# A change to a kernel

A Trainium2 kernel in raw Bass. Each change is traced through the code before it is run; then its result is given, and at the end why.

## The inputs

From the reference program:

~~~python
kernel_name = 'mk_adaln_d2_jaxref_r8_ba14d4'
~~~

The reference program's inputs, by name, type and shape:

~~~text
L0_attn_x: float32 [32, 256, 128]
L0_attn_Wq: float32 [128, 128]
L0_attn_Wk: float32 [128, 128]
L0_attn_Wv: float32 [128, 128]
L0_attn_Wo: float32 [128, 128]
L0_attn_ln_g: float32 [128]
L0_attn_ln_b: float32 [128]
L0_attn_head_scales: float32 [8]
L0_attn_head_dirs: float32 [8, 3]
L0_ffn_gate_w: bfloat16 [32, 128]
L0_ffn_bias: float32 [32]
L0_ffn_W1: bfloat16 [32, 128, 64]
L0_ffn_W3: bfloat16 [32, 128, 64]
L0_ffn_W2: bfloat16 [32, 64, 128]
L0_ffn_sw1: bfloat16 [64, 128]
L0_ffn_sw3: bfloat16 [64, 128]
L0_ffn_sw2: bfloat16 [128, 64]
L0_c: float32 [32, 128]
L0_wmod: float32 [128, 768]
L1_attn_Wk: float32 [128, 128]
L1_attn_bk: float32 [128]
L1_attn_Wq: float32 [128, 128]
L1_attn_bq: float32 [128]
L1_attn_Wv: float32 [128, 128]
L1_attn_bv: float32 [128]
L1_attn_Wbeta: float32 [16, 128]
L1_attn_bbeta: float32 [16]
L1_attn_conv_k: float32 [128, 4]
L1_attn_conv_q: float32 [128, 4]
L1_attn_conv_v: float32 [128, 4]
L1_attn_rms_w: float32 [8]
L1_attn_Wout: float32 [128, 128]
L1_attn_bout: float32 [128]
L1_ffn_norm_scale: float32 [128]
L1_ffn_w_router: float32 [8, 128]
L1_ffn_w_up: float32 [8, 704, 128]
L1_ffn_w_down: float32 [8, 128, 352]
L1_c: float32 [32, 128]
L1_wmod: float32 [128, 768]
~~~

## The kernel

This version passes the check below. Parts that the changes do not touch are left out, as marked.

~~~python
from contextlib import ExitStack
import numpy as np
import concourse.bass as bass
from concourse import mybir
F32 = mybir.dt.float32
BF16 = mybir.dt.bfloat16
U32 = mybir.dt.uint32
ALU = mybir.AluOpType
ACT = mybir.ActivationFunctionType
AX = mybir.AxisListType
B, T, D = 32, 256, 128
N = B * T
LN_EPS = 1e-5
RMS_EPS = 1e-6
CH = 512
NCH = N // CH
BPC = CH // T
H0, DH0 = 8, 16
GROUPS, PER = 2, 4
SLOT = 32
KB = T // SLOT
NEG = -1e30
SCALE0 = 1.0 / DH0 ** 0.5
GEO_D = 3
# ... lines 25 to 30 left out
def constants():
    p = np.arange(128)
    quad, slot = p // SLOT, p % SLOT
# ... lines 34 to 36 left out
    f["mean"] = np.full((128, 128), 1.0 / 128)
    half = DH0 // 2
    inv = (1.0 / np.float32(10000.0) ** (np.arange(0, DH0, 2, dtype=np.float32) / np.float32(DH0))).astype(np.float32)
    freqs = np.outer(np.arange(T, dtype=np.float32), inv).astype(np.float32).astype(np.float64)
    cos, sin = np.zeros((128, T)), np.zeros((128, T))
    for i in range(128):
        cos[i] = np.cos(freqs[:, i % half])
        sin[i] = np.sin(freqs[:, i % half]) * (-1 if i % DH0 < half else 1)
# ... lines 45 to 52 stand in the diff
    f["by_head"] = (p % H1)[:, None] == np.arange(H1)[None, :]
    m = np.arange(SLOT)
    for half in range(2):
        f[f"head_sum{half}"] = (h[:, None] == (m % H1)[None, :]) & (m // H1 == half)[None, :]
    f["less_own"] = -1.0 * (p[:, None] % DH1 == np.arange(DH1)[None, :])
    t = np.arange(1, T + 1, dtype=np.float64)
    f["step"] = np.broadcast_to(t, (128, T))
    at = 128 * np.arange(T // 128)[None, :] + p[:, None] + 1.0
# ... lines 61 to 64 left out
    f["row_no"] = p[:, None]
    f["tile_no"] = np.broadcast_to(np.arange(N // 128, dtype=np.float64), (128, N // 128))
    f["past"] = N + p[:, None]
    tile, choice = np.meshgrid(np.arange(N // 128), np.arange(K1), indexing="ij")
    f["choice_row"] = 128.0 * (tile + choice * (N // 128) + 1.0).reshape(1, -1) + p[:, None]
    f = {k: np.ascontiguousarray(v, dtype=np.float32) for k, v in f.items()}
    b = {}
    b["spread_bf"] = (p % (2 * SLOT) < SLOT)[:, None] & (slot[:, None] == slot[None, :])
# ... lines 73 to 78 stand in the diff
    at, out = 0, {}
    for k, v in tables.items():
        out[k] = (at, at + v.shape[1])
        at += v.shape[1]
    return out, at
class Named(dict):
    def __getattr__(self, name):
# ... lines 86 to 88 left out
class Scope(ExitStack):
# ... lines 90 to 92 left out
    def sb(self, name, shape, dt=F32):
        return self.enter_context(self.nc.sbuf_tensor(f"{self.name}_{name}", shape, dt))
    def ps(self, name, shape=(128, 512), dt=F32):
        return self.enter_context(self.nc.psum_tensor(f"{self.name}_{name}", list(shape), dt))
    def sems(self, names, tag=""):
        made = {n: self.nc.alloc_semaphore(f"{self.name}_{n}{tag}") for n in names.split()}
        self.taken += made.values()
        return Named(made)
# ... lines 101 to 112 left out
def refine_roots(nc, dve, y, t, v, made, at):
    if at:
        dve.wait_ge(made, at)
    nc.vector.scalar_tensor_tensor(t, y, Rstd.CUBE, y, ALU.mult, ALU.mult).then_inc(made, 1)
    dve.wait_ge(made, at + 1)
    nc.vector.tensor_tensor(t, t, v, ALU.mult).then_inc(made, 1)
    dve.wait_ge(made, at + 2)
    nc.vector.scalar_tensor_tensor(t, t, -1.25 / Rstd.CUBE, t, ALU.add, ALU.mult).then_inc(made, 1)
    dve.wait_ge(made, at + 3)
    nc.vector.scalar_tensor_tensor(y, t, 1.875, y, ALU.add, ALU.mult).then_inc(made, 1)
    dve.wait_ge(made, at + 4)
    nc.vector.scalar_tensor_tensor(t, y, -0.5, y, ALU.mult, ALU.mult).then_inc(made, 1)
# ... lines 125 to 129 left out
def load_phase(nc, dram, g):
# ... lines 131 to 133 left out
    with Scope(nc, "load") as s:
        rows = s.sb("rows", [128, 4, PAR, TILES, D])
        unit = s.sb("unit", [128, PAR, TILES, D])
# ... lines 137 to 162 left out
        both = range(PAR)
# ... lines 164 to 245 left out
        def _(act):
            def modulate(i):
                for par in both:
# ... lines 249 to 252 left out
                    for j in range(BPC):
                        b = batch(i, par, j)
                        last = nc.scalar.activation(h[:, i % 3, par, j * T:(j + 1) * T], channel[par][:, j * T:(j + 1) * T],
                                                    ACT.Identity, scale=g.mod[:, 0, 1, bass.ds(b, 1)],
                                                    bias=g.mod[:, 0, 0, bass.ds(b, 1)])
                    last.then_inc(k[par].modulated, 1)
            def norm2(i):
                run = i + 1
                act.wait_ge(c.shift, run + 1)
                for par in both:
# ... lines 263 to 265 left out
                    for r in range(TILES):
                        j = SIDE + par * TILES + r
                        last = nc.scalar.activation(unit2[:, par, r, :], token[par][:, 128 * r:128 * r + 128], ACT.Identity,
                                                    scale=y[:, run % 2, j:j + 1], bias=shift[:, run % 2, j:j + 1])
                    last.then_inc(k[par].unit2, 1)
            def affine(i):
                for par in both:
                    act.wait_ge(k[par].by_channel2, i + 1)
                    nc.scalar.activation(g.xnT[:, cols(i, par)], channel2[par][:, :], ACT.Identity,
                                         scale=ln[:, 0:1], bias=ln[:, 1:2]).then_inc(k[par].xn, 1)
# ... lines 276 to 369 left out
        def _(pool):
            def norm(i, run, first):
                pool.wait_ge(c.shift, run + 1)
                for par in both:
# ... lines 374 to 376 left out
                    for r in range(TILES):
                        j = first + par * TILES + r
                        last = nc.gpsimd.tensor_scalar(unit[:, par, r, :], rows[:, i % 4, par, r, :], y[:, run % 2, j:j + 1],
                                                       shift[:, run % 2, j:j + 1], ALU.mult, ALU.add)
                    last.then_inc(k[par].unit, 1)
            norm(0, 0, 0)
            norm(1, 0, SIDE)
            for i in range(0, LAST - 1):
                norm(i + 2, i + 1, 0)
UNITS = (((6, 0, 256), (7, 256, 256)), ((4, 0, 192), (5, 192, 192), (0, 384, 64), (1, 448, 64)), ((2, 0, 128), (3, 128, 128)))
# ... lines 387 to 401 stand in the diff
        tk = s.sb("tk", [128, 2, T])
        q = s.sb("q", [128, 2, T])
        kk = s.sb("k", [128, 2, T])
# ... lines 405 to 420 stand in the diff
        aoT = s.sb("aoT", [128, KB, PAIRS, DH0])
        ao = s.sb("ao", [128, T])
        gated = s.sb("gated", [128, T])
# ... lines 424 to 440 stand in the diff
            sp.dma_start(dirs[:, :, :], dram["dirs"]).then_inc(k.w_in, 16)
            sp.dma_start(wo[:, :], dram["wo"]).then_inc(k.w_in, 16)
            sp.dma_start(hs[:, :], dram["hs"]).then_inc(k.w_in, 16)
        @block.tensor
        def _(pe):
            pe.wait_ge(k.w_in, 64)
# ... lines 447 to 453 stand in the diff
                if b > 2:
                    pe.wait_ge(k.gated, b - 2)
                project(k_wide_ps[:, 0:T], 2, b)
                project(k_wide_ps[:, T:2 * T], 3, b).then_inc(k.k_made, 1)
            def front_geo(b, par):
                if b == 0:
                    pe.wait_ge(k.signed, 2)
                pe.wait_ge(k.tq, b + 1)
                pe.wait_ge(k.q_ready, b + 1)
                nc.tensor.matmul(q_rows_ps[:, 0:T], dirs[:, 0, :], q[:, par, :], start=True, stop=True)
# ... lines 464 to 481 stand in the diff
                        rows = slice(HALF * gr, HALF * gr + HALF)
                        two = S[:, gr, c - size:c + size].rearrange("p (n j) -> p n j", n=2)
                        nc.tensor.matmul(two[:, :, size - 2 * SLOT:size], g.t("spread_bf")[rows, :],
                                         g.t("mask_pair")[rows, :].rearrange("p (n j) -> p n j", n=2),
                                         start=n == odd[0][0], stop=False, skip_group_check=True, tile_position=(HALF * gr, 0))
                for n, c, size in UNITS[u]:
                    for gr in both:
                        rows = slice(HALF * gr, HALF * gr + HALF)
                        seen = SLOT * (n + 1) if n in TRIMMED else size
# ... lines 491 to 504 stand in the diff
                pe.wait_ge(k.v_diag, GROUPS * (b + 1))
                pe.wait_ge(k.out_turned, b)
# ... lines 507 to 520 stand in the diff
            scores(0, 0, 0)
            scores(0, 0, 1)
            for b in range(B):
                par = b % 2
                more = b + 1 < B
# ... lines 526 to 599 stand in the diff
            def front_qk(b):
                dve.wait_ge(k.q_ready, b)
                dve.wait_ge(k.q_made, b + 1)
                nc.vector.tensor_tensor(tq[:, :, :].rearrange("p s t -> p (s t)"), q_rows_ps[:, :], g.t("rope"), ALU.mult)\
                    .then_inc(k.tq, 1)
                dve.wait_ge(k.k_ready, b)
                dve.wait_ge(k.k_made, b + 1)
                nc.vector.tensor_tensor(tk[:, :, :].rearrange("p s t -> p (s t)"), k_wide_ps[:, :], g.t("rope"), ALU.mult)\
                    .then_inc(k.tk, 1)
            def front_v(b):
# ... lines 610 to 651 stand in the diff
                nc.vector.transpose(oT[:, :].rearrange("p o n i -> p (o n i)"), O[:, :, :].rearrange("p o t -> p (o t)"))\
                    .then_inc(k.out_turned, 1)
            def reciprocals(b):
                dve.wait_ge(k.out_turned, b + 1)
                nc.vector.reciprocal(coef[:, :, :].rearrange("p o n -> p (o n)"), oT[:, :, :, DH0].rearrange("p o n -> p (o n)"))\
                    .then_inc(k.recip, 1)
            def turn_mixed(b):
                dve.wait_ge(k.combined, b + 1)
                dve.wait_ge(k.out_made, b)
                nc.vector.transpose(ao[:, :], aoT[:, :, :, :].rearrange("p n o d -> p (n o d)")).then_inc(k.mixed_turned, 1)
            nc.vector.memset(v_diag[:, :, :, :, :], 0.0).then_inc(k.cleared, 1)
# ... lines 663 to 714 stand in the diff
        @block.gpsimd
        def _(pool):
            def diagonal(out, rows, mask, heads, size):
                return nc.gpsimd.tensor_tensor(out, rows[:, :, None, :].to_broadcast([128, KB, heads, size]),
                                               mask[:, None, :, None].to_broadcast([128, KB, heads, size]), ALU.mult)
            def combine(b):
                pool.wait_ge(k.recip, b + 1)
                nc.gpsimd.tensor_tensor(coef[:, :, :], coef[:, :, :],
                                        share[:, :, :].rearrange("p o s -> p (o s)")[:, :, None].to_broadcast([128, 2 * PAIRS, KB]),
                                        ALU.mult).then_inc(k.coef, 1)
                pool.wait_ge(k.coef, b + 1)
                pool.wait_ge(k.combined, b)
                nc.gpsimd.tensor_tensor(scaled[:, :, :, :].rearrange("p o n d -> p (o n) d"),
                                        oT[:, :, :, 0:DH0].rearrange("p o n d -> p (o n) d"),
                                        coef[:, :, :].rearrange("p o n -> p (o n)")[:, :, None].to_broadcast([128, 2 * PAIRS * KB, DH0]),
                                        ALU.mult).then_inc(k.scaled, 1)
                pool.wait_ge(k.scaled, b + 1)
                if b > 0:
                    pool.wait_ge(k.mixed_turned, b)
                kinds = scaled[:, :, :, :].rearrange("p (o s) n d -> p o s n d", s=2)
                nc.gpsimd.tensor_tensor(aoT[:, :, :, :].rearrange("p n o d -> p o n d"), kinds[:, :, 0], kinds[:, :, 1], ALU.add)\
                    .then_inc(k.combined, 1)
            def add_turned(b, par):
                pool.wait_ge(k.tq, b + 1)
                if b > 1:
                    pool.wait_ge(k.rows_made, b - 1)
                    pool.wait_ge(k.q_diag, b - 1)
                nc.gpsimd.tensor_tensor(q[:, par], tq[:, 0], tq[:, 1], ALU.add).then_inc(k.q_ready, 1)
# ... lines 743 to 751 stand in the diff
                pool.wait_ge(k.geo_weighed, b)
                for gr in both:
                    diagonal(v_diag[:, gr, :, :, 0:DH0], v_rows[:, :, gr, :], g.t("own_in_pair"), 2, DH0).then_inc(k.v_diag, 1)
            def spread_queries(b, par):
# ... lines 756 to 810 stand in the diff
class Chain:
    def __init__(self, eng, sem, per, it):
        self.eng, self.sem, self.per, self.it, self.n = eng, sem, per, it, 0
    def __call__(self, ins, wait=True):
        ins.then_inc(self.sem, 1)
        self.n += 1
        assert self.n <= self.per
# ... lines 818 to 822 left out
ROW = D + E0
def route_phase(nc, dram, g):
    SIDE = PAR * TILES
    CHOICES = SIDE * K0
# ... lines 827 to 830 left out
    with Scope(nc, "route") as s:
        gate_w = s.sb("gate_w", [128, E0], BF16)
        gate_wf = s.sb("gate_wf", [128, E0])
        bias = s.sb("bias", [128, E0])
        iota = s.sb("iota", [128, CAP], BF16)
        before = s.sb("before", [128, 128], BF16)
        ones = s.sb("ones", [128, 128], BF16)
# ... lines 838 to 840 left out
        unit = s.sb("unit", [128, PAR * CH])
# ... lines 842 to 846 left out
        rows = s.sb("rows", [128, 2, SIDE, ROW])
        score = s.sb("score", [128, 2, SIDE, E0])
# ... lines 849 to 860 left out
        own = s.sb("own", [128, SIDE, K0, E0])
        slot = s.sb("slot", [128, CHOICES])
        off = s.sb("off", [128, CHOICES, CAP], BF16)
        by_slot = s.sb("by_slot", [128, CHOICES, CAP], BF16)
# ... lines 865 to 877 left out
        pair = lambda i: bass.ds(i * (PAR * CH), PAR * CH)
# ... lines 879 to 965 left out
        def _(act):
# ... lines 967 to 970 left out
            def modulate(i):
                act.wait_ge(c.unit, i + 1)
                for j in range(PAR * BPC):
                    b = i * (PAR * BPC) + j
                    last = nc.scalar.activation(g.xnT[:, bass.ds(b * T, T)], unit[:, j * T:(j + 1) * T], ACT.Identity,
                                                scale=g.mod[:, 0, 4, bass.ds(b, 1)], bias=g.mod[:, 0, 3, bass.ds(b, 1)])
# ... lines 977 to 988 left out
            def weigh(i):
                at = i % 2
# ... lines 991 to 1038 left out
            nc.vector.tensor_copy(before[:, :], g.t("before")).then_inc(c.consts, 1)
            nc.vector.tensor_copy(ones[:, :], g.t("ones")).then_inc(c.consts, 1)
# ... lines 1041 to 1137 left out
def experts_phase(nc, dram, g):
    LAST = E0 // PAR - 1
    AHEAD = 8
    with Scope(nc, "exp") as s:
# ... lines 1142 to 1145 left out
        rows = s.sb("rows", [128, E0 * ROW])
# ... lines 1147 to 1152 left out
        turned = s.ps("turned")
# ... lines 1154 to 1180 left out
        def _(pe):
            def turn(i):
# ... lines 1183 to 1188 left out
            def make_up(i):
# ... lines 1190 to 1192 left out
                for half in range(2):
                    for par in range(PAR):
                        at = (half * PAR + par) * 128
# ... lines 1196 to 1285 left out
def project_phase(nc, dram, g):
# ... lines 1287 to 1291 left out
    with Scope(nc, "proj") as s:
# ... lines 1293 to 1295 left out
        bias = s.sb("bias", [128, 4])
# ... lines 1297 to 1315 left out
        front = [s.ps(f"front{par}") for par in range(PAR)]
        made = [s.ps(f"made{n}") for n in range(4)]
# ... lines 1318 to 1327 left out
        both = range(PAR)
# ... lines 1329 to 1333 left out
        def unit(i, par):
            return g.vT[:, cols(i, par)].rearrange("p (r c) -> p r c", c=D)
# ... lines 1336 to 1728 left out
def delta_phase(nc, dram, g):
    COLS = B * DH1
    HALF = B // 2
# ... lines 1732 to 1734 left out
    QUAD = 4
# ... lines 1736 to 1738 left out
    AHEAD = 3
# ... lines 1740 to 1744 left out
        A = s.sb("A", [128, 8, COLS])
# ... lines 1746 to 2020 left out
def mix_phase(nc, dram, g):
# ... lines 2022 to 2032 left out
    with Scope(nc, "mix") as s:
# ... lines 2034 to 2047 left out
        unit = s.sb("unit", [128, PAR, TILES, D])
        h4 = s.sb("h4", [128, PAR, CH])
        rows = s.sb("rows", [128, 2, PAR, TILES, K1, ROW1])
        ids = s.sb("ids", [128, N // 128, K1], U32)
        slot = s.sb("slot", [128, N // 128 * K1], U32)
# ... lines 2053 to 2062 left out
        before = s.sb("before", [128, 128], BF16)
        ones = s.sb("ones", [128, 128], BF16)
        score = s.sb("score", [128, SIDE, E1])
# ... lines 2066 to 2076 left out
        own = s.sb("own", [128, SIDE, K1, E1])
# ... lines 2078 to 2080 left out
        front = [s.ps(f"front{par}") for par in range(PAR)]
# ... lines 2082 to 2094 left out
        both = range(PAR)
# ... lines 2096 to 2322 left out
            nc.vector.tensor_copy(before[:, :], g.t("before")).then_inc(c.consts, 1)
            nc.vector.tensor_copy(ones[:, :], g.t("ones")).then_inc(c.consts, 1)
# ... lines 2325 to 2460 left out
                table(nc.vector.tensor_tensor_scan(ends[:, :], g.t("ones")[:, 0:E1], used[:, :], 0.0, ALU.mult, ALU.add), wait=False)
# ... lines 2462 to 2501 left out
        def _(pool):
# ... lines 2503 to 2515 left out
            def send(i):
# ... lines 2517 to 2528 left out
                for par in both:
                    pool.wait_ge(k[par].rows_read, i + 1)
                    for j in range(TILES):
                        for n in range(K1):
                            at = (first + par * TILES + j) * K1 + n
# ... lines 2534 to 2542 left out
def ffn_phase(nc, dram, g):
    P = len(HC)
    RING = 16
    AHEAD = 2
    BEHIND = 2
    WIDE = P * 128
    with Scope(nc, "ffn") as s:
# ... lines 2550 to 2561 left out
        def _(sp):
            for n in range(TILES1):
                row = nc.sync.value_load(g.tile_row[0:1, n:n + 1], min_val=0, max_val=E1 * CAP1 + (E1 - 1) * 128)
# ... lines 2565 to 2576 left out
        def _(pe):
            def turn(n):
# ... lines 2579 to 2677 left out
def combine_phase(nc, dram, g, out):
    DEEP = 4
    with Scope(nc, "comb") as s:
        rows = s.sb("rows", [128, DEEP, K1, TILES, D])
# ... lines 2682 to 2701 left out
        def _(pe):
            def turn(c):
# ... lines 2704 to 2734 left out
        def _(dve):
            def add(c):
                dve.wait_ge(rows_in[c % DEEP], 32 * (c // DEEP + 1))
                if c > 1:
                    dve.wait_ge(k.turned, c - 1)
                nc.vector.tensor_tensor(mixed[:, c % 2], rows[:, c % DEEP, 0], rows[:, c % DEEP, 1], ALU.add).then_inc(k.mixed, 1)
            def gate(c):
                dve.wait_ge(k.turned, c + 1)
# ... lines 2743 to 2757 left out
def launch_arrays(inputs):
# ... lines 2759 to 2767 left out
    out["ln"] = np.stack([a["L0_attn_ln_g"], a["L0_attn_ln_b"]], 1)
    def packed(w):
        return w.reshape((GROUPS, PER, DH0) + w.shape[1:]).swapaxes(0, 1).reshape(w.shape)
    half = DH0 // 2
    turn = np.concatenate([np.arange(half, DH0), np.arange(half)])
    turned = lambda w: w.reshape(H0, DH0, D)[:, turn].reshape(D, D)
    wq, wk, wv = (a[f"L0_attn_W{n}"] for n in "qkv")
# ... lines 2775 to 2791 stand in the diff
    out["sw13"] = np.stack([a["L0_ffn_sw1"].T, a["L0_ffn_sw3"].T], 1)
    out["sw2"] = a["L0_ffn_sw2"].T
    out["w13"] = np.concatenate([a["L0_ffn_W1"], a["L0_ffn_W3"]], 2).transpose(1, 0, 2)
    out["w2"] = a["L0_ffn_W2"].transpose(1, 0, 2)
    out["w1_qkv"] = np.stack([a[f"L1_attn_W{n}"].T for n in "kqv"], 1)
    out["w_beta"] = a["L1_attn_Wbeta"].T
    out["b1"] = np.stack([a[f"L1_attn_b{n}"] for n in "kqv"] + [np.repeat(a["L1_attn_bbeta"], DH1)], 1)
    out["taps"] = np.stack([a[f"L1_attn_conv_{n}"] for n in "kqv"], 1)
    out["v_taps"] = a["L1_attn_conv_v"].T.reshape(1, -1)
    at = np.arange(D)
# ... lines 2802 to 2810 left out
def build(nc, dram, out):
# ... lines 2812 to 2814 left out
    with ExitStack() as ctx:
# ... lines 2816 to 2818 left out
        def t(name):
            if name in cols:
                return g.tab[:, cols[name][0]:cols[name][1]]
            return g.tab_bf[:, cols_bf[name][0]:cols_bf[name][1]]
        g.t = t
        g.mod = ctx.enter_context(nc.sbuf_tensor("mod", [128, 2, 6, B], F32))
# ... lines 2825 to 2827 left out
        g.rows = nc.dram_tensor("rows", (N + CAP, ROW), F32, kind="Internal").ap()
# ... lines 2829 to 2842 left out
        g.bT = rates.enter_context(nc.sbuf_tensor("bT", [128, N], F32))
# ... lines 2844 to 2849 left out
        g.tile_row = ctx.enter_context(nc.sbuf_tensor("tile_row", [128, TILES1], mybir.dt.int32))
# ... lines 2851 to 2866 left out
~~~

## The check

Each version is built for the chip and then run in the instruction-level simulator with its race detector on. The run must end, and the outputs must be finite and agree with the reference within bounds. A version can fail by a data race, a semaphore race, a deadlock, NaN or inf, wrong values, a read of memory that it has not written, or a refusal by the build. The simulator fills memory that was never written with NaN and refuses most reads of bytes that still belong to an earlier tile.

## Change 1, to the kernel above

~~~diff
--- before.py
+++ after.py
@@ -45,8 +45,14 @@
     f["rope"] = np.concatenate([cos, sin], axis=1)
     f["own_in_pair"] = (quad % 2)[:, None] == np.arange(2)[None, :]
     f["own_scaled"] = SCALE0 * ((p // DH0 % PER)[:, None] == np.arange(PER)[None, :])
-    f["scan_start"] = np.where(slot < GROUPS, 1.0, -3e38)[:, None]
-    f["mask_own"] = np.where(slot[:, None] < np.arange(SLOT)[None, :], NEG, 0.0)
+    row = p % (2 * SLOT)
+    rate, bound = row < PER, (row >= PER) & (row < 3 * PER)
+    f["scan_start"] = np.where(rate, 1.0, -3e38)[:, None]
+    f["scan_cap"] = np.broadcast_to(np.where(rate, 1.0, 3e38)[:, None], (128, T))
+    f["row_cap"] = np.where(rate, 3e38, 0.0)[:, None]
+    f["rate_row"], f["bound_row"] = rate[:, None], bound[:, None]
+    head = np.where(rate, row, np.where(bound, (row - PER) // 2, -1))
+    f["own_row"] = head[:, None] == np.arange(PER)[None, :]
     h = p // DH1
     f["same_head"] = h[:, None] == h[None, :]
     f["to_head"] = h[:, None] == (p % H1)[None, :]
@@ -73,6 +79,7 @@
     late = slot[:, None] < np.arange(2 * SLOT)[None, :]
     own, none = np.where(late, NEG, 0.0), np.zeros((128, SLOT))
     b["mask_pair"] = np.concatenate([own, none, own[:, 0:SLOT]], axis=1)
+    b["mask_turned"] = np.tile(np.where(slot[:, None] > np.arange(SLOT)[None, :], NEG, 0.0), (1, 2))
     b = {k: np.ascontiguousarray(v, dtype=np.float32) for k, v in b.items()}
     return f, b
 def table_columns(tables):
@@ -387,15 +394,18 @@
 TURNS = ((6, 0), (4, 1), (0, 1), (2, 2))
 TURNED_BEFORE = (1, 3, 4)
 TRIMMED = (4, 6)
-NU = len(UNITS)
+WIDE = tuple(T - SLOT * n for n in range(KB))
+GEO_A, GEO_B, GEO_C = ((0, 0), (1, 256), (7, 480)), ((2, 0), (3, 192), (4, 352)), ((5, 256), (6, 352))
+GEO_AT = {**{n: c for n, c in GEO_A}, **{n: 512 + c for n, c in GEO_B}, **{n: 992 + c - 256 for n, c in GEO_C}}
+A, B_, C = 3, 4, 5
+NU = 5
 PAIRS, HALF = PER // 2, 2 * SLOT
-BOUND = GROUPS
 PAIR_OFF = [SLOT * (2 * (n // 2) * (n // 2 + 1) + n % 2 * (2 * (n // 2) + 2)) for n in range(KB + 1)]
 def attention_phase(nc, dram, g):
     with Scope(nc, "attn") as s:
         w = s.sb("w", [128, 5, 128])
         wo = s.sb("wo", [128, 128])
-        dirs = s.sb("dirs", [128, 2 + GROUPS, 128])
+        dirs = s.sb("dirs", [128, 2, 128])
         hs = s.sb("hs", [128, PAIRS])
         share = s.sb("share", [128, PAIRS, 2])
         tq = s.sb("tq", [128, 2, T])
@@ -405,16 +415,14 @@
         q_diag = s.sb("q_diag", [128, 2, KB, PER, SLOT])
         v_rows = s.sb("v_rows", [128, KB, GROUPS, DH0])
         v_diag = s.sb("v_diag", [128, GROUPS, KB, 2, SLOT])
-        geo_rows = s.sb("geo_rows", [128, 2, T])
+        key_rows = s.sb("key_rows", [128, T])
+        key_diag = s.sb("key_diag", [128, 2, KB, PER, SLOT])
         run_max = s.sb("run_max", [128, T])
-        geo_cols = s.sb("geo_cols", [128, 2, KB, SLOT])
-        kp_wide = s.sb("kp_wide", [128, 2, GROUPS, KB, SLOT])
-        geo_own = s.sb("geo_own", [128, 2, GROUPS, KB, SLOT])
+        query_rows = s.sb("query_rows", [128, 2, T])
         mx = s.sb("mx", [128, GROUPS, KB])
         p_att = s.sb("p_att", [128, GROUPS, PAIR_OFF[KB]])
-        PITCH = T + SLOT
-        p_geo = s.sb("p_geo", [128, GROUPS, KB * PITCH])
-        turned = s.sb("turned", [128, 2, GROUPS, KB * T])
+        p_geo = s.sb("p_geo", [128, GROUPS, sum(WIDE)])
+        turned = s.sb("turned", [128, GROUPS, KB * T])
         oT = s.sb("oT", [128, PAIRS, 2 * KB, SLOT])
         coef = s.sb("coef", [128, PAIRS * 2, KB])
         scaled = s.sb("scaled", [128, PAIRS * 2, KB, DH0])
@@ -424,17 +432,20 @@
         score = [s.ps(f"score{i}", (128, GROUPS, 2 * T)) for i in range(2)]
         q_rows_ps, k_wide_ps = (s.ps(name) for name in ("q_rows", "k_wide"))
         O = s.ps("out", (128, PAIRS, 2 * T))
-        k = s.sems("w_in cleared signed ones share_ready q_made k_made v_made rows_made kp_made tq tk q_ready k_ready q_diag v_turned"
-                   " v_diag rows_copied kp_copied ran_max bounds_made cols_turned geo_cols geo_own own_exp geo_exp"
-                   " att_turned geo_turned att_weighed geo_weighed recip coef scaled combined out_turned mixed_turned out_made gated"
+        k = s.sems("w_in cleared signed ones share_ready q_made k_made v_made rows_made tq tk q_ready k_ready q_diag v_turned"
+                   " v_diag keys_copied key_diag ran_max moving"
+                   " att_turned att_weighed geo_weighed recip coef scaled combined out_turned mixed_turned out_made gated"
                    " x_done")
-        by_slot = [s.sems("scored max_read att_exp", n) for n in range(2)]
+        by_unit = [s.sems("made max_read exped", n) for n in range(NU + 1)]
         block = s.block()
         tokens = lambda b: bass.ds(b * T, T)
         both = range(GROUPS)
-        def unit(b, u):
-            at = NU * b + u
-            return score[at % 2], by_slot[at % 2], at // 2
+        def buffer(b, u):
+            return score[(NU * b + min(u, NU * (u != C) + 2 * (u == C))) % 2]
+        def wait_buffer(engine, b, u):
+            earlier, of = divmod(NU * b + u - 2, NU)
+            if earlier >= 0:
+                engine.wait_ge(by_unit[C if of == 2 else of].exped, earlier + 1)
         @block.sync
         def _(sp):
             sp.dma_start(w[:, :, :], dram["w_attn"]).then_inc(k.w_in, 16)
@@ -447,7 +458,8 @@
             def project(out, n, b):
                 return nc.tensor.matmul(out, w[:, n, :], g.xnT[:, tokens(b)], start=True, stop=True)
             def front_qk(b):
-                pe.wait_ge(k.rows_copied, b)
+                pe.wait_ge(k.keys_copied, b)
+                pe.wait_ge(k.moving, b)
                 project(q_rows_ps[:, 0:T], 0, b)
                 project(q_rows_ps[:, T:2 * T], 1, b).then_inc(k.q_made, 1)
                 pe.wait_ge(k.v_turned, b)
@@ -464,18 +476,14 @@
                 pe.wait_ge(k.tk, b + 1)
                 pe.wait_ge(k.k_ready, b + 1)
                 nc.tensor.matmul(q_rows_ps[:, T:2 * T], dirs[:, 1, :], kk[:, par, :], start=True, stop=True).then_inc(k.rows_made, 1)
-                for gr in both:
-                    last = nc.tensor.matmul(k_wide_ps[:, gr * T:(gr + 1) * T], dirs[:, 2 + gr, :], kk[:, par, :],
-                                            start=True, stop=True)
-                last.then_inc(k.kp_made, 1)
             def front_v(b):
-                pe.wait_ge(k.kp_copied, b + 1)
+                pe.wait_ge(k.tk, b + 1)
                 project(k_wide_ps[:, 0:T], 4, b).then_inc(k.v_made, 1)
             def scores(b, par, u):
-                S, by, turn = unit(b, u)
+                S = buffer(b, u)
                 pe.wait_ge(k.q_diag, b + 1)
                 pe.wait_ge(k.k_ready, b + 1)
-                pe.wait_ge(by.att_exp, turn)
+                wait_buffer(pe, b, u)
                 odd = UNITS[u][1::2]
                 for n, c, size in odd:
                     for gr in both:
@@ -491,14 +499,40 @@
                         last = nc.tensor.matmul(S[:, gr, c:c + seen], q_diag[rows, par, n], kk[rows, par, 0:seen],
                                                 start=False, stop=n == UNITS[u][-1][0], skip_group_check=True,
                                                 tile_position=(HALF * gr, 0))
-                last.then_inc(by.scored, 1)
+                last.then_inc(by_unit[u].made, 1)
+            def geo(b, par, u, parts):
+                S = buffer(b, u)
+                pe.wait_ge(k.moving, b + 1)
+                pe.wait_ge(k.key_diag, b + 1)
+                if u != C:
+                    wait_buffer(pe, b, u)
+                starts = [c for _, c in parts]
+                for group in (starts[0:2], starts[2:]):
+                    for gr in both:
+                        rows = slice(HALF * gr, HALF * gr + HALF)
+                        apart = group[1] - group[0] if len(group) == 2 else SLOT
+                        if group:
+                            own = S[:, gr, group[0]:group[0] + len(group) * apart].rearrange("p (n j) -> p n j", n=len(group))
+                            nc.tensor.matmul(own[:, :, 0:SLOT], g.t("spread_bf")[rows, :],
+                                             g.t("mask_turned")[rows, 0:len(group) * SLOT].rearrange("p (n j) -> p n j", j=SLOT),
+                                             start=u != C and group[0] == starts[0], stop=False, skip_group_check=True,
+                                             tile_position=(HALF * gr, 0))
+                for n, c in parts:
+                    for gr in both:
+                        rows = slice(HALF * gr, HALF * gr + HALF)
+                        last = nc.tensor.matmul(S[:, gr, c:c + WIDE[n]], key_diag[rows, par, n], query_rows[rows, par, SLOT * n:T],
+                                                start=False, stop=n == parts[-1][0], skip_group_check=True,
+                                                tile_position=(HALF * gr, 0))
+                last.then_inc(by_unit[u].made, 1)
             def weigh(kind):
                 for n in range(KB):
                     for pair in range(PAIRS):
                         rows = slice(HALF * pair, HALF * pair + HALF)
                         for gr in both:
+                            weights = p_geo[rows, gr, GEO_AT[n]:GEO_AT[n] + WIDE[n]] if kind else \
+                                turned[rows, gr, n * T + SLOT * n:(n + 1) * T]
                             last = nc.tensor.matmul(O[HALF * gr:HALF * gr + HALF, pair, kind * T + SLOT * n:kind * T + T],
-                                                    v_diag[rows, gr, n], turned[rows, kind, gr, n * T + SLOT * n:(n + 1) * T],
+                                                    v_diag[rows, gr, n], weights,
                                                     start=n == 0, stop=n == KB - 1, tile_position=(HALF * pair, HALF * gr))
                 return last
             def weigh_att(b):
@@ -507,14 +541,14 @@
                 pe.wait_ge(k.att_turned, len(TURNS) * (b + 1))
                 weigh(0).then_inc(k.att_weighed, 1)
             def weigh_geo(b):
-                pe.wait_ge(k.geo_turned, b + 1)
+                pe.wait_ge(by_unit[B_].exped, b + 1)
                 weigh(1).then_inc(k.geo_weighed, 1)
             def mix(b):
                 pe.wait_ge(k.v_turned, min(b + 2, B))
                 pe.wait_ge(k.mixed_turned, b + 1)
                 nc.tensor.matmul(k_wide_ps[:, T:2 * T], wo[:, :], ao[:, :], start=True, stop=True).then_inc(k.out_made, 1)
             front_qk(0)
-            pe.wait_ge(k.cleared, 4)
+            pe.wait_ge(k.cleared, 3)
             pe.wait_ge(k.ones, PER)
             front_geo(0, 0)
             front_v(0)
@@ -526,74 +560,65 @@
                 if more:
                     front_qk(b + 1)
                 scores(b, par, 2)
-                if b > 0:
-                    weigh_geo(b - 1)
+                geo(b, par, C, GEO_C)
+                geo(b, par, A, GEO_A)
                 if more:
                     front_geo(b + 1, 1 - par)
+                    front_v(b + 1)
+                geo(b, par, B_, GEO_B)
+                if more:
                     scores(b + 1, 1 - par, 0)
-                    front_v(b + 1)
                     scores(b + 1, 1 - par, 1)
                 weigh_att(b)
                 if b > 0:
                     mix(b - 1)
-            weigh_geo(B - 1)
+                weigh_geo(b)
             mix(B - 1)
         @block.scalar
         def _(act):
-            act.wait_ge(k.cleared, 4)
-            def own_exps(b, par):
-                act.wait_ge(k.geo_own, 3 * (b + 1))
-                act.wait_ge(k.geo_turned, b)
-                nc.scalar.activation(p_geo[:, :, :].rearrange("p g (n i) -> p g n i", i=PITCH)[:, :, :, 0:SLOT], geo_own[:, par], ACT.Exp)\
-                    .then_inc(k.own_exp, 1)
-            def geo_exps(b, par, pair):
-                act.wait_ge(k.geo_cols, b + 1)
-                act.wait_ge(k.kp_copied, b + 1)
-                for n in (2 * pair, 2 * pair + 1):
-                    if n > 0:
-                        for gr in both:
-                            last = nc.scalar.activation(p_geo[:, gr, n * T:n * T + SLOT * n],
-                                                        kp_wide[:, par, gr, 0:n, :].rearrange("p n i -> p (n i)"), ACT.Exp,
-                                                        scale=geo_cols[:, par, n, gr:gr + 1],
-                                                        bias=geo_cols[:, par, n, BOUND + 2 * gr:BOUND + 2 * gr + 1])
-                last.then_inc(k.geo_exp, 1)
+            act.wait_ge(k.cleared, 3)
+            def geo_exps(b, u, parts):
+                S = buffer(b, u)
+                act.wait_ge(by_unit[u].made, b + 1)
+                act.wait_ge(k.geo_weighed, b)
+                c = parts[0][1]
+                at, size = GEO_AT[parts[0][0]], sum(WIDE[n] for n, _ in parts)
+                nc.scalar.activation(p_geo[:, :, at:at + size], S[:, :, c:c + size], ACT.Exp).then_inc(by_unit[u].exped, 1)
             def att_exps(b, u):
-                S, by, turn = unit(b, u)
+                S = buffer(b, u)
                 if b > 0:
                     act.wait_ge(k.att_turned, len(TURNS) * (b - 1) + TURNED_BEFORE[u])
-                act.wait_ge(by.max_read, turn + 1)
+                act.wait_ge(by_unit[u].max_read, b + 1)
                 for n, c, _ in UNITS[u]:
                     for gr in both:
                         last = nc.scalar.activation(p_att[:, gr, PAIR_OFF[n]:PAIR_OFF[n] + SLOT * (n + 1)],
                                                     S[:, gr, c:c + SLOT * (n + 1)], ACT.Exp, bias=mx[:, gr, n:n + 1])
-                last.then_inc(by.att_exp, 1)
-            def front(b, par):
+                last.then_inc(by_unit[u].exped, 1)
+            def copy_keys(b):
                 act.wait_ge(k.rows_made, b + 1)
-                act.wait_ge(k.bounds_made, b)
-                nc.scalar.activation(geo_rows[:, :, :].rearrange("p s t -> p (s t)"), q_rows_ps[:, :], ACT.Copy)\
-                    .then_inc(k.rows_copied, 1)
-                act.wait_ge(k.kp_made, b + 1)
-                nc.scalar.activation(kp_wide[:, par].rearrange("p g n i -> p (g n i)"), k_wide_ps[:, :], ACT.Copy)\
-                    .then_inc(k.kp_copied, 1)
+                act.wait_ge(k.key_diag, b)
+                nc.scalar.activation(key_rows[:, :], q_rows_ps[:, T:2 * T], ACT.Identity, scale=g.t("rate_row")[:, 0:1],
+                                     bias=g.t("bound_row")[:, 0:1]).then_inc(k.keys_copied, 1)
             def gate(b):
                 act.wait_ge(k.out_made, b + 1)
                 act.wait_ge(k.x_done, b)
                 nc.scalar.activation(gated[:, :], k_wide_ps[:, T:2 * T], ACT.Copy, scale=g.mod[:, 0, 2, bass.ds(b, 1)])\
                     .then_inc(k.gated, 1)
-            front(0, 0)
+            copy_keys(0)
+            att_exps(0, 0)
+            att_exps(0, 1)
             for b in range(B):
-                par = b % 2
-                for u in range(NU):
-                    att_exps(b, u)
-                own_exps(b, par)
-                geo_exps(b, par, 0)
+                att_exps(b, 2)
+                geo_exps(b, C, GEO_C)
+                geo_exps(b, A, GEO_A)
+                geo_exps(b, B_, GEO_B)
                 if b + 1 < B:
-                    front(b + 1, 1 - par)
-                geo_exps(b, par, 1)
-                geo_exps(b, par, 2)
-                geo_exps(b, par, 3)
+                    copy_keys(b + 1)
+                    att_exps(b + 1, 0)
                 if b > 0:
                     gate(b - 1)
+                if b + 1 < B:
+                    att_exps(b + 1, 1)
             gate(B - 1)
         @block.vector
         def _(dve):
@@ -610,42 +635,31 @@
                 dve.wait_ge(k.v_made, b + 1)
                 dve.wait_ge(k.v_diag, GROUPS * b)
                 nc.vector.transpose(v_rows[:, :, :, :].rearrange("p n g d -> p (n g d)"), k_wide_ps[:, 0:T]).then_inc(k.v_turned, 1)
-            def front_extremes(b):
-                dve.wait_ge(k.rows_copied, b + 1)
-                dve.wait_ge(k.cols_turned, b)
-                kp = geo_rows[:, 1, :]
-                nc.vector.tensor_tensor_scan(run_max[:, :], kp, kp, g.t("scan_start"), ALU.max, ALU.max).then_inc(k.ran_max, 1)
-            def front_cols(b, par):
-                dve.wait_ge(k.bounds_made, b + 1)
+            def front_moving(b, par):
+                dve.wait_ge(k.rows_made, b + 1)
+                dve.wait_ge(k.moving, b)
+                kp = q_rows_ps[:, T:2 * T]
+                nc.vector.tensor_tensor_scan(run_max[:, :], kp, g.t("scan_cap"), g.t("scan_start"), ALU.max, ALU.min).then_inc(k.ran_max, 1)
+                dve.wait_ge(k.ran_max, b + 1)
                 if b > 1:
-                    dve.wait_ge(k.geo_exp, KB // 2 * (b - 1))
-                nc.vector.transpose(geo_cols[:, par].rearrange("p n i -> p (n i)"), run_max[:, :]).then_inc(k.cols_turned, 1)
-                dve.wait_ge(k.cols_turned, b + 1)
-                low = geo_cols[:, par, :, BOUND:BOUND + 2 * GROUPS].rearrange("p n (g s) -> p n g s", s=2)
-                nc.vector.tensor_tensor(low[:, :, :, 0], low[:, :, :, 0], low[:, :, :, 1], ALU.min).then_inc(k.geo_cols, 1)
+                    dve.wait_ge(by_unit[B_].made, b - 1)
+                nc.vector.scalar_tensor_tensor(query_rows[:, par, :], q_rows_ps[:, 0:T], g.t("row_cap")[:, 0:1], run_max[:, :],
+                                               ALU.min, ALU.mult).then_inc(k.moving, 1)
             def read_max(b, u):
-                S, by, turn = unit(b, u)
-                dve.wait_ge(by.scored, turn + 1)
+                S = buffer(b, u)
+                dve.wait_ge(by_unit[u].made, b + 1)
                 for n, c, size in UNITS[u][0::2]:
                     last = nc.vector.tensor_reduce(mx[:, :, n:n + 2], S[:, :, c:c + 2 * size].rearrange("p g (n j) -> p g n j", n=2),
                                                    AX.X, ALU.max, negate=True)
-                last.then_inc(by.max_read, 1)
-            def by_key(kind, n):
-                keys = turned[:, kind].rearrange("p g (j q) -> p g j q", q=T)
+                last.then_inc(by_unit[u].max_read, 1)
+            def by_key(n):
+                keys = turned[:, :, :].rearrange("p g (j q) -> p g j q", q=T)
                 return keys[:, :, 0:n + 2, SLOT * n:SLOT * n + 2 * SLOT].rearrange("p g j (n i) -> p g n j i", n=2)
             def turn_att(b, n, u):
-                _, by, turn = unit(b, u)
-                dve.wait_ge(by.att_exp, turn + 1)
+                dve.wait_ge(by_unit[u].exped, b + 1)
                 dve.wait_ge(k.att_weighed, b)
-                nc.vector.transpose(by_key(0, n), p_att[:, :, PAIR_OFF[n]:PAIR_OFF[n + 2]]
+                nc.vector.transpose(by_key(n), p_att[:, :, PAIR_OFF[n]:PAIR_OFF[n + 2]]
                                     .rearrange("p g (n j i) -> p g n j i", n=2, i=SLOT)).then_inc(k.att_turned, 1)
-            def turn_geo(b, pair):
-                n = 2 * pair
-                dve.wait_ge(k.own_exp, b + 1)
-                dve.wait_ge(k.geo_exp, KB // 2 * b + pair + 1)
-                dve.wait_ge(k.geo_weighed, b)
-                return nc.vector.transpose(by_key(1, n), p_geo[:, :, n * T:(n + 2) * T]
-                                           .rearrange("p g (n j i) -> p g n j i", n=2, i=SLOT)[:, :, :, 0:n + 2, :])
             def turn_out(b):
                 dve.wait_ge(k.combined, b)
                 dve.wait_ge(k.geo_weighed, b + 1)
@@ -663,52 +677,42 @@
             nc.vector.memset(mx[:, :, :], 0.0).then_inc(k.cleared, 1)
             nc.vector.memset(p_att[:, :, :], 0.0).then_inc(k.cleared, 1)
             front_qk(0)
-            dve.wait_ge(k.cleared, 4)
+            dve.wait_ge(k.cleared, 3)
             for h in range(PER):
                 nc.vector.memset(v_diag[SLOT * h:SLOT * h + SLOT, :, :, h % 2, DH0:DH0 + 1], 1.0).then_inc(k.ones, 1)
             dve.wait_ge(k.w_in, 64)
             nc.vector.tensor_copy(share[:, :, 1], hs[:, :]).then_inc(k.share_ready, 1)
             nc.vector.tensor_scalar(share[:, :, 0], hs[:, :], -1.0, 1.0, ALU.mult, ALU.add).then_inc(k.share_ready, 1)
             for kind in range(2):
-                minus = dirs[:, kind, :].rearrange("p (h i) -> p h i", i=SLOT)[:, :, BOUND:BOUND + 2 * GROUPS]
-                minus = minus.rearrange("p h (g s) -> p h g s", s=2)[:, :, :, kind]
+                minus = dirs[:, kind, :].rearrange("p (g r) -> p g r", r=HALF)[:, :, PER:3 * PER]
+                minus = minus.rearrange("p g (h s) -> p g h s", s=2)[:, :, :, kind]
                 nc.vector.tensor_scalar(minus, minus, -1.0, None, ALU.mult).then_inc(k.signed, 1)
-            front_extremes(0)
+            front_moving(0, 0)
             front_v(0)
-            front_cols(0, 0)
             read_max(0, 0)
             read_max(0, 1)
             for b in range(B):
                 par = b % 2
                 more = b + 1 < B
                 if b > 0:
-                    turn_geo(b - 1, 3).then_inc(k.geo_turned, 1)
+                    turn_out(b - 1)
+                    reciprocals(b - 1)
                 if more:
                     front_qk(b + 1)
                 read_max(b, 2)
                 turn_att(b, *TURNS[0])
-                if b > 0:
-                    turn_out(b - 1)
                 turn_att(b, *TURNS[1])
-                if b > 0:
-                    reciprocals(b - 1)
+                if more:
+                    front_moving(b + 1, 1 - par)
                 turn_att(b, *TURNS[2])
-                if more:
-                    front_extremes(b + 1)
                 turn_att(b, *TURNS[3])
                 if more:
                     front_v(b + 1)
-                turn_geo(b, 0)
-                if more:
-                    front_cols(b + 1, 1 - par)
-                turn_geo(b, 1)
                 if b > 0:
                     turn_mixed(b - 1)
-                turn_geo(b, 2)
                 if more:
                     read_max(b + 1, 0)
                     read_max(b + 1, 1)
-            turn_geo(B - 1, 3).then_inc(k.geo_turned, 1)
             turn_out(B - 1)
             reciprocals(B - 1)
             turn_mixed(B - 1)
@@ -743,9 +747,7 @@
                 pool.wait_ge(k.tk, b + 1)
                 if b > 1:
                     for u in (1, 2):
-                        _, by, turn = unit(b - 2, u)
-                        pool.wait_ge(by.scored, turn + 1)
-                    pool.wait_ge(k.kp_made, b - 1)
+                        pool.wait_ge(by_unit[u].made, b - 1)
                 nc.gpsimd.tensor_tensor(kk[:, par], tk[:, 0], tk[:, 1], ALU.add).then_inc(k.k_ready, 1)
             def spread_values(b):
                 pool.wait_ge(k.v_turned, b + 1)
@@ -756,55 +758,37 @@
                 pool.wait_ge(k.q_ready, b + 1)
                 if b > 1:
                     for u in (1, 2):
-                        _, by, turn = unit(b - 2, u)
-                        pool.wait_ge(by.scored, turn + 1)
+                        pool.wait_ge(by_unit[u].made, b - 1)
                 diagonal(q_diag[:, par], q[:, par].rearrange("p (n i) -> p n i", i=SLOT), g.t("own_scaled"), PER, SLOT)\
                     .then_inc(k.q_diag, 1)
             def add(b):
                 pool.wait_ge(k.gated, b + 1)
                 x = g.xT[:, tokens(b)]
                 nc.gpsimd.tensor_tensor(x, x, gated[:, :], ALU.add).then_inc(k.x_done, 1)
-            def bounds(b):
-                pool.wait_ge(k.rows_copied, b + 1)
-                pool.wait_ge(k.ran_max, b + 1)
-                nc.gpsimd.tensor_tensor(run_max[:, :], run_max[:, :], geo_rows[:, 0, :], ALU.mult).then_inc(k.bounds_made, 1)
-            def own_blocks(b, par):
-                shape = [128, GROUPS, KB, SLOT]
-                rate = geo_cols[:, par, :, 0:GROUPS].rearrange("p n g -> p g n")[:, :, :, None].to_broadcast(shape)
-                bound = geo_cols[:, par, :, BOUND:BOUND + 2 * GROUPS].rearrange("p n (g s) -> p g n s", s=2)[:, :, :, 0:1]\
-                    .to_broadcast(shape)
-                pool.wait_ge(k.geo_cols, b + 1)
-                pool.wait_ge(k.kp_copied, b + 1)
+            def spread_keys(b, par):
+                pool.wait_ge(k.keys_copied, b + 1)
                 if b > 1:
-                    pool.wait_ge(k.own_exp, b - 1)
-                nc.gpsimd.tensor_tensor(geo_own[:, par], kp_wide[:, par], rate, ALU.mult).then_inc(k.geo_own, 1)
-                pool.wait_ge(k.geo_own, 3 * b + 1)
-                nc.gpsimd.tensor_tensor(geo_own[:, par], geo_own[:, par], bound, ALU.add).then_inc(k.geo_own, 1)
-                pool.wait_ge(k.geo_own, 3 * b + 2)
-                nc.gpsimd.tensor_tensor(geo_own[:, par], geo_own[:, par], g.t("mask_own")[:, None, None, :].to_broadcast(shape),
-                                        ALU.add).then_inc(k.geo_own, 1)
-            nc.gpsimd.memset(p_geo[:, :, :], 0.0).then_inc(k.cleared, 1)
+                    pool.wait_ge(by_unit[B_].made, b - 1)
+                diagonal(key_diag[:, par], key_rows[:, :].rearrange("p (n i) -> p n i", i=SLOT), g.t("own_row"), PER, SLOT)\
+                    .then_inc(k.key_diag, 1)
             add_turned(0, 0)
             spread_queries(0, 0)
+            spread_keys(0, 0)
             pool.wait_ge(k.share_ready, 2)
-            bounds(0)
             pool.wait_ge(k.ones, PER)
-            own_blocks(0, 0)
             for b in range(B):
                 par = b % 2
                 more = b + 1 < B
                 if b > 1:
                     add(b - 2)
+                spread_values(b)
                 if more:
                     add_turned(b + 1, 1 - par)
                     spread_queries(b + 1, 1 - par)
-                spread_values(b)
-                if more:
-                    bounds(b + 1)
                 if b > 0:
                     combine(b - 1)
                 if more:
-                    own_blocks(b + 1, 1 - par)
+                    spread_keys(b + 1, 1 - par)
             add(B - 2)
             combine(B - 1)
             add(B - 1)
@@ -2775,17 +2759,14 @@
     out["w_attn"] = np.stack([w.T for w in (wq, turned(wq), wk, turned(wk), packed(wv))], 1)
     to_head = np.arange(H0).reshape(GROUPS, PAIRS, 2).swapaxes(1, 2)
     out["wo"] = a["L0_attn_Wo"].T.reshape(H0, DH0, D)[to_head.reshape(-1)].reshape(D, D)
-    dirs = np.zeros((H0, DH0, 2 + GROUPS, PER, SLOT), np.float32)
+    dirs = np.zeros((H0, DH0, 2, GROUPS, HALF), np.float32)
     for gr in range(GROUPS):
         for h in range(PER):
             head = gr * PER + h
             to = a["L0_attn_head_dirs"][head]
-            dirs[head, :GEO_D, 0, h, gr] = to
-            for at in (BOUND + 2 * gr, BOUND + 2 * gr + 1):
-                dirs[head, :GEO_D, 0, h, at] = to
-                dirs[head, :GEO_D, 1, h, at] = to
-            dirs[head, :GEO_D, 2 + gr, h, :] = to[:, None]
-    out["dirs"] = dirs.reshape(128, 2 + GROUPS, 128)
+            for at in (h, PER + 2 * h, PER + 2 * h + 1):
+                dirs[head, :GEO_D, :, gr, at] = to[:, None]
+    out["dirs"] = dirs.reshape(128, 2, 128)
     out["hs"] = np.repeat(a["L0_attn_head_scales"][to_head].reshape(2 * GROUPS, 1, PAIRS), SLOT, 1).reshape(D, PAIRS)
     out["gate_w"] = a["L0_ffn_gate_w"].T
     out["gate_bias"] = a["L0_ffn_bias"][None, :]
~~~

### Trace

1. The diff, hunk by hunk.
- Tables: adds `scan_cap` (256 columns), `row_cap`, `rate_row`, `bound_row`, `own_row` and bf16 `mask_turned`; changes `scan_start`; drops `mask_own`.
- Constants: `WIDE`, `GEO_A/B/C`, `GEO_AT`, `NU = 5`. `dirs` shrinks to two kinds.
- SBUF: `key_rows`, `key_diag`, `query_rows` are new; `geo_rows`, `geo_cols`, `kp_wide`, `geo_own` go; `p_geo` and `turned` shrink.
- Semaphores: `by_unit[0..5]`, `moving`, `keys_copied`, `key_diag`. `buffer` and `wait_buffer` replace `unit`.
- PE: `geo` units C, A, B_ write the score banks; `weigh` reads `p_geo` directly.
- ACT: three geo exps, `copy_keys`. DVE: `front_moving`; geo turns go. Pool: `spread_keys`; `bounds` and `own_blocks` go.
- Launch: new `dirs` layout.

2. Tables and algebra. `dirs[head, :GEO_D, :, gr, at]` has shape (3, 2), and `to[:, None]` broadcasts to it. `minus` flips query row s=0 and key row s=1. The scan gives min(max(1, kp), 1) = 1 on rate rows and a running maximum on bound rows. `min(q, row_cap) * run_max` gives q on rate rows. On the two bound rows it gives min(-q,0)·max(k) and min(q,0)·max(-k), whose sum is -max(q·k). `copy_keys` gives kp on rate rows, 1 on bound rows, 0 on padding, so the contraction is q·k minus its bound. Padding queries give min(0,0)·0 = 0, so the values stay finite.

3. Layout. The widths are 256, 224, 192, 160, 128, 96, 64, 32, summing to 1152. A fills columns 0..512, B_ 0..480, C 256..416. `GEO_AT` gives A at 0, B_ at 512, C at 992, ending at 1152. Output width T-32n equals `WIDE[n]`. `mask_turned` masks key slot > query slot, and C's empty second group is skipped by `if group`. Every operand of `weigh` is the right shape.

4. Accumulate bits. C never uses `start`. Unit 2's first odd matmul, n=3, has `start=True` and clears both banks across all quadrants; columns 256..416 stay clear, so C's mask overwrites and its product then adds. A and B_ clear at their first mask only, and the single third block follows with `start=False`. The groups do not clear each other.

5. Buffers. For b=0 the units 0,1,2,C,A,B_ take scores 0,1,0,0,1,0; for b=1 they take 1,0,1,1,0,1. `wait_buffer(0,·,2)` waits `by_unit[0].exped` 1; A waits unit 1; B_ waits C's exped 1; unit 0 of b=1 waits A's exped 1; unit 1 waits B_'s. At b=31, unit 2 has divmod(155,5) = (31,0), hence exped 32. Reuse across these units is covered.

6. Do the new waits form a cycle? Prologue: PE reaches `front_geo(0)` after `signed` 2 and `q_ready` 1, DVE then passes `rows_made` 1, ACT copies keys, Pool makes `key_diag` 1. Loop 0: C and A proceed, `front_geo(1)` needs DVE's `front_qk(1)` and Pool's `add_turned(1)`, both earlier than any wait on B_. B_ needs C's exp; ACT gets there after `read_max(0,2)`. `weigh_geo(0)` closes the PE trip. In middle trip b, DVE's `turn_out(b-1)` waits `geo_weighed` b, incremented at the end of PE's previous trip; Pool's `combine(b-1)` and DVE's `turn_mixed(b-1)` then feed `mix(b-1)`. At b=31 the `more` blocks vanish, and the tails run `mix(31)` after `turn_mixed(31)`. `cleared` reaches 3 from DVE alone. No cycle is found.

7. Reuse of SBUF. `key_diag` and `query_rows` have two parities, and their writers wait B_'s `made` b-1, which follows C and A on PE. `key_rows` waits `key_diag`; `p_geo` waits `geo_weighed`. The removed `kp_made` wait covered reads of `kk` that are gone; `rows_made` and the two `made` waits cover the rest.

8. Spaces and legality. PSUM is 4+1+1+2 = 8 banks. The attention scope shrinks. `scalar_tensor_tensor` and the scan each take one PSUM tensor; `spread_keys` on GpSimd uses SBUF only. How tight other phases are with the larger table is not printed.

9. PSUM exclusivity of C. Does anything hold C away while unit 2 is read? Unit 2 occupies columns 0..256 of each group's bank and ends with `by_unit[2].made`. DVE's `read_max(b,2)` starts on that count and reads `S[:, :, 0:256]`. PE's next work is `geo(b, par, C, GEO_C)`, which waits only `moving` b+1 and `key_diag` b+1, with `if u != C: wait_buffer`. At b=0 both counts can already be 1. C writes columns 256..416 of the same two banks on all 128 partitions. Neither `max_read` nor `exped` of unit 2 is waited for, and ACT's `att_exps(b, 2)` reads those banks too. The Trainium skill's PSUM page says a TensorE write and a VectorE or ScalarE read in one bank and quadrant collide even at disjoint columns, and that guarding must be by bank. No line orders these accesses.

10. A second place. After `rows_made`, ACT's `copy_keys` reads `q_rows_ps[:, T:2 * T]` while DVE's scan reads the same columns, and the multiply reads columns 0..T. Neither waits for the other. Both are reads, so no bytes race, but the same page counts two readers on one bank as a collision. Before the change only ACT read these rows.

11. By contrast, `k_wide_ps` stays guarded. `mix(b-1)` waits `mixed_turned` b, and `turn_mixed(b-1)` follows `front_v(b+1)` on DVE, so the value read is over. `front_qk` waits `gated` before a new write.

12. Weighing. Values, counts and reuse come out right; byte ranges never overlap unordered. What remains is C writing a bank while DVE and ACT may read unit 2 there, present in every batch, with the paired reads of `q_rows_ps` second. The forecast is a PSUM bank conflict, first met at `read_max(0, 2)` against `geo(0, 0, C, GEO_C)`. The remaining doubt is whether the detector separates disjoint columns of a bank.

Verdict before the run: it fails with a data race (chance of passing: 41 in 100).

### Result

The version failed with a data race.

~~~text
PsumBankConflict: PSUM bank conflict (core 0): DVE READ(attn_q_rows) and the earlier Activation READ(attn_q_rows) both use PSUM bank 4, partitions 0-31, and nothing orders them: the earlier instruction is Activation instruction #114 and engine DVE is only synchronized with Activation instructions through #113.
Prior Instruction I-6388 : ACT Activation wait:S[attn_key_diag]>=0 out=[dt.float32@attn_key_rows_set:[[256, 128], [1, 256]]] in=[dt.float32@attn_q_rows_set+256:[[512, 128], [1, 256]], dt.float32@tables_sb_set+1161:[[2353, 128], [1, 1]], dt.float32@tables_sb_set+1160:[[2353, 128], [1, 1]], 0] func=ActivationFunctionType.Identity  update:S[attn_keys_copied]++1
Current Instruction I-7590 : DVE TensorScalarPtr wait:S[attn_moving]>=0 out=[dt.float32@attn_run_max_set:[[256, 128], [1, 256]]] in=[dt.float32@attn_q_rows_set+256:[[512, 128], [1, 256]], dt.float32@tables_sb_set+902:[[2353, 128], [1, 1]], dt.float32@tables_sb_set+903:[[2353, 128], [1, 256]]] op0=AluOpType.max reverse0=False op1=AluOpType.min reverse1=False apply_transpose=False is_tensor_scalar_addr=False is_scalar_tensor_tensor=True is_tensor_tensor_scan=True negate_second_output=False  update:S[attn_ran_max]++1
~~~

## Trying a fix

Step 10 found this: Activation I-6388 is `copy_keys`, DVE I-7590 the scan of `front_moving`; both read `attn_q_rows` from column 256 in bank 4. The pair needs an order, here `copy_keys` after `moving`. Step 9's slip, C beside unit 2's readers, needs one too.

~~~diff
--- before.py
+++ after.py
@@ -597,4 +597,5 @@
             def copy_keys(b):
                 act.wait_ge(k.rows_made, b + 1)
+                act.wait_ge(k.moving, b + 1)
                 act.wait_ge(k.key_diag, b)
                 nc.scalar.activation(key_rows[:, :], q_rows_ps[:, T:2 * T], ACT.Identity, scale=g.t("rate_row")[:, 0:1],
@@ -649,4 +650,6 @@
                 S = buffer(b, u)
                 dve.wait_ge(by_unit[u].made, b + 1)
+                if u == 2:
+                    dve.wait_ge(by_unit[C].made, b + 1)
                 for n, c, size in UNITS[u][0::2]:
                     last = nc.vector.tensor_reduce(mx[:, :, n:n + 2], S[:, :, c:c + 2 * size].rearrange("p g (n j) -> p g n j", n=2),
~~~

`moving` counts after both DVE reads of `q_rows_ps`, so `copy_keys` follows them. `read_max(b, 2)` now follows C's last write, and ACT follows through `max_read`. No cycle appears: `front_moving(b + 1)` needs only exps that ACT issues before `copy_keys(b + 1)`, and C needs `moving` and `key_diag` from the previous trip. Counts and space stay unchanged. The remaining risk is a hidden fault in left-out lines or in the new algebra. Chance of passing: 84 in 100.

The patched version passed the check.

The patched version passed, so the reported conflict is gone; it was not run on a chip, and no run tested the `read_max` hunk alone. Both orders cure by bank. Given up are `copy_keys` beside the DVE reads and `read_max(b, 2)` beside C. The kept `rows_made` wait is implied by `moving`. "needs only exps" is false: `front_moving(b + 1)` also waits for `rows_made`, `moving` and, for b > 0, B_'s `made`.

## Why change 1 failed

The rule is in the Trainium skill's PSUM page: two different engines on one bank and quadrant collide, even read against read. Before the change ACT alone read the rows that `front_geo` makes in `q_rows_ps`, and copied them to `geo_rows`; the scan read that copy after `k.rows_copied`. On a chip the results could be wrong too: the page reports measured ScalarE-read against VectorE-read collisions, with status 1004 and mostly wrong data.

The trace in hindsight. Step 10 decided it, naming the two reads and the missing order. But the verdict put another cause first.

Step 12 is false at "first met at `read_max(0, 2)` against `geo(0, 0, C, GEO_C)`": the message reports the ACT key copy against the DVE scan. It is also false at "byte ranges never overlap unordered": both engines read the same columns T to 2T.

Step 9's fault stands in the failing code, though no run reports it. The patched version removes it: `read_max` for unit 2 waits for C's `made`, and `att_exps` follows through `max_read`. Step 12's doubt about disjoint columns stays open, since the reported pair shares its columns.

To carry over. When a change makes a second engine read a PSUM tile directly instead of from an SBUF copy, check that one reader waits for the other; a shared wait on the producer does not order two readers of one bank and quadrant.
